# A change to a kernel

A Trainium2 kernel in raw Bass. Each change is traced through the code before it is run; then its result is given, and at the end why.

## The inputs

From the reference program:

~~~python
kernel_name = 'mk_early_fusion_d1_tok_img768_r4_2a2ab4'
~~~

The reference program's inputs, by name, type and shape:

~~~text
x: float32 [32, 3, 96, 96]
txt: float32 [32, 128, 192]
L0_tok_ln1_g: float32 [768]
L0_tok_ln1_b: float32 [768]
L0_tok_W_lin: float32 [768, 192]
L0_tok_b_lin: float32 [192]
L0_tok_ln2_g: float32 [192]
L0_tok_ln2_b: float32 [192]
L0_tok_pos_embedding: float32 [1, 37, 192]
L0_tok_cls_token: float32 [1, 1, 192]
L0_attn_Wq: float32 [192, 192]
L0_attn_bq: float32 [192]
L0_attn_Wk: float32 [192, 192]
L0_attn_bk: float32 [192]
L0_attn_Wv: float32 [192, 192]
L0_attn_bv: float32 [192]
L0_ffn_ln1_g: float32 [192]
L0_ffn_ln1_b: float32 [192]
L0_ffn_in_w: float32 [576, 192]
L0_ffn_in_b: float32 [576]
L0_ffn_out_w: float32 [192, 192]
L0_ffn_out_b: float32 [192]
L0_ffn_mlp_w1: float32 [192, 768]
L0_ffn_mlp_b1: float32 [768]
L0_ffn_mlp_w2: float32 [768, 192]
L0_ffn_mlp_b2: float32 [192]
L0_ffn_ln2_g: float32 [192]
L0_ffn_ln2_b: float32 [192]
L0_ffn_gate_w: float32 [4, 192]
L0_ffn_gate_b: float32 [4]
L0_ffn_exp_w1: float32 [4, 192, 768]
L0_ffn_exp_b1: float32 [4, 768]
L0_ffn_exp_w2: float32 [4, 768, 192]
L0_ffn_exp_b2: float32 [4, 192]
~~~

## The kernel

This version passes the check below. Parts that the changes do not touch are left out, as marked.

~~~python
from contextlib import ExitStack
import numpy as np
import concourse.bass as bass
from concourse import mybir
F32 = mybir.dt.float32
F32R = mybir.dt.float32r
ALU = mybir.AluOpType
ACT = mybir.ActivationFunctionType
AX_X = mybir.AxisListType.X
P = 128
B = 32
NPATCH = 36
NIMG = NPATCH + 1
NTXT = 128
S = NIMG + NTXT
D = 192
DA = D + 1
PD = 768
HID = 768
NH = 12
HD = D // NH
NE = 4
NF = NE + 1
PAIRS = B // 2
KP = PD // P
KH = HID // P
# ... lines 27 to 29 left out
TB = 120
TG = 4
GT = TB * TG
GROUPS = B * S // GT
assert GROUPS * GT == B * S
PXW = NTXT + 64 + S
TILE_OF = (0, 2, 1)
HEAD_SCALE = float(HD) ** -0.5
class Steps:
    def __init__(self, sem, eng):
        self.sem, self.eng, self.base, self.k = sem, eng, 0, 0
    def at(self, base):
        self.base, self.k = base, 0
    def link(self, ins):
        self.k += 1
        ins.then_inc(self.sem, 1)
        self.eng.wait_ge(self.sem, self.base + self.k)
    def link_aggregate(self, ins, pad):
        self.link(ins)
        self.eng.memset(pad, 0.0)
def build_program(nc, a, out):
    ctx = ExitStack()
    def sem(name):
        return ctx.enter_context(nc.semaphore(name))
    def sb(stack, name, shape, dt=F32):
        return stack.enter_context(nc.sbuf_tensor(name, shape, dt))
    h1d = nc.dram_tensor("h1_scratch", [B, S, D], F32, kind="Internal").ap()
    x1d = nc.dram_tensor("x1_scratch", [B, S, D], F32, kind="Internal").ap()
    PS = ctx.enter_context(nc.psum_tensor("PS", [P, 8, 512], F32))
# ... lines 59 to 119 left out
    two = ctx
    w1r = sb(two, "w1r", [P, NF, 4, HID], F32R)
    w2r = sb(two, "w2r", [P, NF, KH, 2 * D], F32R)
    b2r = sb(two, "b2r", [33, NF, D], F32R)
    ones33 = sb(two, "ones33", [33, TB], F32R)
    onesf = sb(two, "onesf", [33, TB])
    b1c = sb(two, "b1c", [P, NF, KH])
    g2c = sb(two, "g2c", [P, 2])
    b2c = sb(two, "b2c", [P, 2])
    b2rep = sb(two, "b2rep", [P, 2, P])
    gwr = sb(two, "gwr", [P, 4, NE], F32R)
    gbb = sb(two, "gbb", [P, NE])
    tri = sb(two, "tri", [P, NE, NE])
    raw = ExitStack()
    rw1 = sb(raw, "rw1", [P, 2, 2, HID])
    rw2 = sb(raw, "rw2", [P, 2, KH, D])
    rb2 = sb(raw, "rb2", [1, NF, D])
    gwf = sb(raw, "gwf", [P, 2, NE])
    raw.close()
    X = sb(two, "X", [TB, TG, D])
    HH = sb(two, "HH", [TB, TG, D])
# ... lines 141 to 149 stand in the diff
    st2 = sb(two, "st2", [TB, TG, 6])
    mv2 = sb(two, "mv2", [TB, TG, 2])
    ve2 = sb(two, "ve2", [TB, TG])
    rs2 = sb(two, "rs2", [TB, TG])
    lg = sb(two, "lg", [TB, TG, NE])
    gtm = sb(two, "gtm", [TB, TG, NE, NE])
    eqm = sb(two, "eqm", [TB, TG, NE, NE])
    rank = sb(two, "rank", [TB, TG, NE])
    top = sb(two, "top", [TB, TG])
    ldf = sb(two, "ldf", [TB, TG, NE])
    lex = sb(two, "lex", [TB, TG, NE])
# ... lines 161 to 166 stand in the diff
    setup_ps = sem("setup_ps")
    setup_dve = sem("setup_dve")
    setup_act = sem("setup_act")
    attn_const_ready = sem("attn_const_ready")
    patches_in = sem("patches_in")
    txt_in = sem("txt_in")
    dve_step = sem("dve_step")
    pool_step = sem("pool_step")
    var_ready = sem("var_ready")
    rstd_ready = sem("rstd_ready")
# ... lines 177 to 184 left out
    lin_mat_ready = sem("lin_mat_ready")
# ... lines 186 to 209 left out
    cnT_ready = sem("cnT_ready")
    proj_ps = sem("proj_ps")
    x1_ready = sem("x1_ready")
    x1_stored = sem("x1_stored")
    phase_done = sem("phase_done")
    raw_in = [sem("raw_in0"), sem("raw_in1")]
    vec_in = sem("vec_in")
    bias_ps = sem("bias_ps")
    bias_ready = sem("bias_ready")
# ... lines 219 to 224 stand in the diff
    gate_ps = sem("gate_ps")
    ldiff_ready = sem("ldiff_ready")
    lexp_ready = sem("lexp_ready")
    up_ps = sem("up_ps")
    gelu_ready = sem("gelu_ready")
    hid_ready = sem("hid_ready")
    down_ps = sem("down_ps")
    down_read = sem("down_read")
    var2_ready = sem("var2_ready")
    rstd2_ready = sem("rstd2_ready")
    z2_ready = sem("z2_ready")
    acc_init = sem("acc_init")
    out_ready = sem("out_ready")
    out_stored = sem("out_stored")
    def probT_views(g):
        u, c = g // 3, g % 3
        t, half = TILE_OF[u // 2], u % 2
        src = PS[:, 4 + g % 2, 0:3 * P]
        dst = PT[:, 3 * half + c, :, :]
# ... lines 244 to 249 stand in the diff
    def bc(ap, n):
        return ap.rearrange("(o d) -> o d", o=1).to_broadcast([n, ap.shape[-1]])
    @block.sync
    def _(sp):
        count = [0]
        def const(dst, src):
            sp.dma_start(dst, src).then_inc(const_in, 16)
            count[0] += 1
        sp.wait_ge(zeroed, 6)
        def load_pair(i):
            for b in range(2):
                sp.dma_start(XP[64 * b + 1:64 * b + NIMG, :],
                             a["patches"][bass.ds(2 * i + b, 1)].rearrange("o n d -> (o n) d")).then_inc(patches_in, 16)
            sp.dma_start(H[:, 0:2, :], a["txt"][bass.ds(2 * i, 2)].rearrange("b p d -> p b d")).then_inc(txt_in, 16)
# ... lines 264 to 294 left out
        def store_tile(i, src, dst, done):
            sp.dma_start(dst[bass.ds(2 * i, 2), NIMG:S, :].rearrange("b p d -> p b d"), src[:, 0:2, :]).then_inc(done, 16)
            for b in range(2):
                sp.dma_start(dst[bass.ds(2 * i + b, 1), 0:NIMG, :].rearrange("o n d -> (o n) d"),
                             src[64 * b:64 * b + NIMG, 2, :]).then_inc(done, 16)
        def pair(i, more):
            sp.wait_ge(h1_ready, i + 1)
            store_tile(i, H1, h1d, h1_stored)
            if more:
                load_pair(i + 1)
        def x1_store(i):
            sp.wait_ge(x1_ready, i + 1)
            store_tile(i, X1, x1d, x1_stored)
        pair(0, True)
        with sp.Fori(0, PAIRS - 2) as i:
# ... lines 310 to 315 left out
        def vec(dst, src):
            sp.dma_start(dst, src).then_inc(vec_in, 16)
            nvec[0] += 1
        sp.wait_ge(phase_done, 4)
        sp.wait_ge(h1_stored, PAIRS * 48 + 1)
        sp.wait_ge(x1_stored, PAIRS * 48 + 1)
        def load_raw(f):
# ... lines 323 to 325 left out
            sp.dma_start(rw1[:, f % 2, 0, :], w1[0:P, :]).then_inc(s, 16)
            for r in range(2):
                sp.dma_start(rw1[64 * r:64 * r + 64, f % 2, 1, :], w1[P:D, :]).then_inc(s, 16)
            sp.dma_start(rw2[:, f % 2, :, :], w2.rearrange("(k p) d -> p k d", p=P)).then_inc(s, 16)
        load_raw(0)
        vec(b1c[:, 0, :], a["mlp_b1"])
        vec(b1c[:, 1:NF, :], a["exp_b1"])
# ... lines 333 to 335 left out
                vec(g[64 * r:64 * r + 64, 1:2], a[name][P:D].rearrange("(p o) -> p o", o=1))
        vec(rb2[0:1, 0, :], a["mlp_b2"].rearrange("(o d) -> o d", o=1))
        vec(rb2[0:1, 1:NF, :], a["exp_b2"].rearrange("(o e) d -> o e d", o=1))
        vec(gwf[:, 0, :], a["gate_wT"][0:P, :])
        for r in range(2):
            vec(gwf[64 * r:64 * r + 64, 1, :], a["gate_wT"][P:D, :])
        vec(gbb[:, :], bc(a["gate_b"], P))
        load_raw(1)
        for f in range(2, NF):
# ... lines 345 to 367 stand in the diff
    def _(pool):
        nc.gpsimd.memset(XP[:, :], 0.0).then_inc(zeroed, 1)
        nc.gpsimd.memset(g2m[:, :], 0.0).then_inc(zeroed, 1)
        nc.gpsimd.memset(b2m[:, :], 0.0).then_inc(zeroed, 1)
        nc.gpsimd.memset(clsb[:, :], 0.0).then_inc(zeroed, 1)
        nc.gpsimd.memset(wqk[:, :, :, :, :], 0.0).then_inc(zeroed, 1)
        nc.gpsimd.memset(qkb[:, :], 0.0).then_inc(zeroed, 1)
        nc.gpsimd.memset(ident[:, :], 0.0).then_inc(ident_ready, 1)
        pool.wait_ge(ident_ready, 1)
        nc.gpsimd.affine_select(out=ident[:, :], in_=ident[:, :], compare_op=ALU.not_equal, fill=1.0, base=0,
# ... lines 378 to 385 left out
        def rstd(base, k, n):
            pool.wait_ge(var_ready, base + k)
            nc.gpsimd.tensor_tensor(rs[:, k - 1, 0:n], ve[:, k - 1, 0:n], eps_half[:, 0:n], ALU.pow).then_inc(rstd_ready, 1)
        def pre(j, x1_before):
            for k, n in ((1, 1), (2, 1), (3, 3), (4, 3), (5, 3)):
                rstd(j * 5, k, n)
            pool.wait_ge(u_ready, j + 1)
            if x1_before is not None:
                pool.wait_ge(x1_ready, x1_before)
            for t in range(3):
                last = nc.gpsimd.tensor_tensor(UB[:, t, :], U[:, t, :], ob[:, :], ALU.add)
            last.then_inc(ub_ready, 1)
        pre(0, None)
        with pool.Fori(0, PAIRS - 1) as i:
# ... lines 400 to 415 stand in the diff
            return nc.scalar.activation(dst, src, ACT.Copy, scale=scale)
        act.wait_ge(setup_ps, 1)
        copy(AT[:, 0, :], PS[:, 0, 0:DA], float(D) ** -0.5)
        copy(AT[0:65, 1, :], PS[0:65, 0, DA:2 * DA], float(D) ** -0.5).then_inc(setup_act, 1)
        act.wait_ge(setup_ps, 4)
        copy(vbT[:, 0, :], PS[:, 5, 0:P])
        copy(vbT[0:64, 1, :], PS[0:64, 5, P:2 * P]).then_inc(setup_act, 1)
        def transposed(dst, bank, rows, ready):
            copy(dst[:, 0, :, :], PS[:, bank, 0:2 * D].rearrange("p (b c) -> p b c", b=2))
            copy(dst[0:rows, 1, :, :], PS[0:rows, bank + 1, 0:2 * D].rearrange("p (b c) -> p b c", b=2)).then_inc(ready, 1)
        def exps(i, u):
# ... lines 427 to 429 left out
            for c in range(3):
                for r in range(2):
                    to = r * (NTXT + 64)
                    last = nc.scalar.activation(PX[:, u % 2, c, to:to + S], PS[:, 2 * (u % 2) + r, c * S:(c + 1) * S], ACT.Exp,
                                                bias=nb[:, u, 3 * r + c:3 * r + c + 1], scale=HEAD_SCALE)
            last.then_inc(prob_ready, 1)
        def probsT(i, *gs):
            for g in gs:
                act.wait_ge(probT_ps, i * 18 + g + 1)
                copy(*probT_views(g)).then_inc(probT_act_ready, 1)
        def xnT(j):
            act.wait_ge(xnT_ps, j + 1)
            copy(XNT[:, 0:4, :], PS[:, 6, :].rearrange("p (k c) -> p k c", k=4))
            copy(XNT[:, 4:6, :], PS[:, 7, 0:2 * P].rearrange("p (k c) -> p k c", k=2)).then_inc(xnT_ready, 1)
# ... lines 444 to 446 left out
        def lin_mat(j, step):
            dst, w = ((GS, DA), (T1, D), (PM, D))[step]
            for b in range(2):
                act.wait_ge(lin_mat_ps, j * 6 + 2 * step + b + 1)
                copy(dst[:, b, 0, 0:w], PS[:, 6 + b, 0:w])
                copy(dst[0:65, b, 1, 0:w], PS[0:65, 6 + b, w:2 * w]).then_inc(lin_mat_ready, 1)
# ... lines 453 to 455 left out
        def qk(j, ms):
            for m in ms:
# ... lines 458 to 466 left out
        def contextsT(i, b):
            act.wait_ge(ctxT_ps, i * 2 + b + 1)
            src = PS[:, 2 * b, 0:2 * D].rearrange("p (c q) -> p c q", c=2)
            copy(CT[:, 0:2, P * b:P * b + P], src[:, :, 0:P])
            copy(CT[:, 0:2, 2 * P + 64 * b:2 * P + 64 * b + 64], src[:, :, P:D]).then_inc(ctxT_ready, 1)
        def normedT(i):
            act.wait_ge(cnT_ps, i + 1)
            copy(CNT[:, 0, :], PS[:, 0, 0:3 * P])
            copy(CNT[0:64, 1, :], PS[0:64, 1, 0:3 * P]).then_inc(cnT_ready, 1)
        def body(i, j):
            core, pre = i is not None, j is not None
            core and exps(i, 0)
            pre and xnT(j)
            core and probsT(i, 1)
            core and exps(i, 1)
            core and exps(i, 2)
            core and probsT(i, 3)
            core and probsT(i, 5, 7)
            core and exps(i, 3)
# ... lines 486 to 493 stand in the diff
            core and probsT(i, 13)
            core and contextsT(i, 0)
            core and probsT(i, 15, 17)
            core and contextsT(i, 1)
            pre and zT(j)
            pre and qk(j, (0, 1))
            core and normedT(i)
            pre and qk(j, (2, 3, 4, 5))
        body(None, 0)
        with act.Fori(0, PAIRS - 1) as i:
            body(i, i + 1)
        body(PAIRS - 1, None)
        act.wait_ge(x1_ready, PAIRS)
        nc.scalar.activation(ones33[:, :], ident[0:33, 0:TB], ACT.Copy, scale=0.0, bias=1.0).then_inc(phase_done, 1)
        act.wait_ge(vec_in, NVEC * 16)
        act.wait_ge(phase_done, 4)
        for f in range(NF):
            act.wait_ge(raw_in[f % 2], (f // 2 + 1) * 64)
# ... lines 512 to 536 stand in the diff
        tt, ts, cp = nc.vector.tensor_tensor, nc.vector.tensor_scalar, nc.vector.tensor_copy
        stt = nc.vector.scalar_tensor_tensor
        for j in range(4):
            for r in range(2):
                last = nc.vector.memset(parity[32 * j:32 * j + 32, r:r + 1], float(j % 2 == r))
        steps.link(last)
        dve.wait_ge(const_in, NCONST * 16)
        cp(lnp_rep[:, :, :], lnp_b[:, :].unsqueeze(2).to_broadcast([P, KP, P]))
        cp(fb_rep[:, 0, :], fb[:, 0:1].to_broadcast([P, P]))
        cp(fb_rep[0:64, 1, :], fb[0:64, 1:2].to_broadcast([64, P])).then_inc(setup_dve, 1)
        tt(b2m[:, :], b2m[:, :], clsb[:, :], ALU.add)
        dve.wait_ge(setup_ps, 3)
        tt(lin_bias[:, :], lin_bias[:, :], PS[:, 2, 0:D], ALU.add)
        tt(qkb[:, :], qkb[:, :], PS[:, 3, 0:6], ALU.add)
        tt(vb[:, :], vb[:, :], PS[:, 4, 0:D], ALU.add).then_inc(setup_dve, 1)
# ... lines 552 to 558 left out
        steps.link(tt(ob[:, :], ob[:, :], PS[:, 6, 0:D], ALU.add))
        dve.wait_ge(pool_step, 4)
        tt(qb[:, :, :], qkb[:, :].rearrange("p (c w) -> p c w", w=2)[:, :, 0:1].to_broadcast([P, 3, 2]),
# ... lines 562 to 565 left out
        setup_steps = steps.k
        def stats(j, k, src, n, wide=False):
            for t in range(2 if wide else n):
                last = nc.vector.bn_stats(st[:, k - 1, t, :], src(t))
            steps.link_aggregate(last, pad[:, 0:1])
            for t in range(n):
                last = nc.vector.bn_aggr(mv[:, k - 1, t, :], st[:, k - 1, 0:2, :] if wide else st[:, k - 1, t, :])
            steps.link(last)
            ts(ve[:, k - 1, 0:n], mv[:, k - 1, 0:n, 1], EPS, None, ALU.add).then_inc(var_ready, 1)
        def normed(j, k, src, dst, n):
            dve.wait_ge(rstd_ready, j * 5 + k)
            for t in range(n):
                last = ts(dst(t), src(t), mv[:, k - 1, t, 0:1], rs[:, k - 1, t:t + 1], ALU.subtract, ALU.mult)
# ... lines 579 to 584 left out
        def token_stats(j):
            dve.wait_ge(tok_ps, j + 1)
            steps.link(tt(Y[:, :], PS[:, 6, 0:D], lin_bias[:, :], ALU.add))
            stats(j, 2, lambda t: Y[:, :], 1)
        def tokens(j):
            dve.wait_ge(rstd_ready, j * 5 + 2)
            steps.link(stt(Y2[:, :], Y[:, :], mv[:, 1, 0, 0:1], g2m[:, :], ALU.subtract, ALU.mult))
            steps.link(stt(H[:, 2, :], Y2[:, :], rs[:, 1, 0:1], b2m[:, :], ALU.mult, ALU.add))
# ... lines 593 to 596 left out
        def lin_out(j):
            dve.wait_ge(lin_ps, j + 1)
            dve.wait_ge(h1_stored, j * 48 + 1)
            tt(H1[:, 0:2, :], PS[:, 6, 0:2 * D].rearrange("p (t d) -> p t d", t=2), H[:, 0:2, :], ALU.add)
            tt(H1[:, 2, :], PS[:, 7, 0:D], H[:, 2, :], ALU.add).then_inc(h1_ready, 1)
# ... lines 602 to 611 left out
        def values(j):
            dve.wait_ge(v_ps, j + 1)
            cp(VX[:, 0, :, :, 0:HD], PS[:, 6, 0:2 * D].rearrange("p (b h e) -> p b h e", b=2, h=NH))
            for r in range(2):
                dst = VX[64 * r:64 * r + NIMG, 1, :, :, 0:HD].rearrange("p b (g r) e -> p (b g) r e", r=2)[:, :, r, :]
                src = PS[0:NIMG, 7, 0:2 * D].rearrange("p (g r e) -> p g r e", r=2, e=HD)[:, :, r, :]
                last = cp(dst, src)
            last.then_inc(v_ready, 1)
        def maxima(i, u):
            dve.wait_ge(score_ps, i * 6 + u + 1)
            src = PS[:, 2 * (u % 2):2 * (u % 2) + 2, 0:3 * S].rearrange("p a (s k) -> p a s k", s=3)
            steps.link(nc.vector.tensor_reduce(mx[:, u, :].rearrange("p (a s) -> p a s", a=2), src, AX_X, ALU.max))
            ts(nb[:, u, :], mx[:, u, :], -HEAD_SCALE, None, ALU.mult).then_inc(max_ready, 1)
        def probsT(i, *gs):
            for g in gs:
                dve.wait_ge(probT_ps, i * 18 + g + 1)
                cp(*probT_views(g)).then_inc(probT_dve_ready, 1)
        def contextsT(i):
            dve.wait_ge(ctxT_ps, i * 2 + 2)
            src = PS[:, 1, 0:2 * D].rearrange("p (b q) -> p b q", b=2)
            cp(CT[:, 2, 0:2 * P].rearrange("p (b q) -> p b q", b=2), src[:, :, 0:P])
            cp(CT[:, 2, 2 * P:3 * P].rearrange("p (b q) -> p b q", b=2), src[:, :, P:D]).then_inc(ctxT2_ready, 1)
        def contexts(i):
            for t in range(3):
                dve.wait_ge(ctx_ps, i * 3 + t + 1)
                src = PS[:, 3 + t, 0:NH * 32].rearrange("p (h e) -> p h e", h=NH)
                steps.link(nc.vector.reciprocal(rec[:, t, :], src[:, :, HD]))
                tt(CN[:, t, :].rearrange("p (h e) -> p h e", h=NH), src[:, :, 0:HD],
                   rec[:, t, :].unsqueeze(2).to_broadcast([P, NH, HD]), ALU.mult).then_inc(ctx_ready, 1)
        def x1_out(i):
# ... lines 642 to 644 left out
            tt(X1[:, 0:2, :], PS[:, 2, 0:2 * D].rearrange("p (t d) -> p t d", t=2), UB[:, 0:2, :], ALU.add)
            tt(X1[:, 2, :], PS[:, 3, 0:D], UB[:, 2, :], ALU.add).then_inc(x1_ready, 1)
        def body(i, j):
            core, pre = i is not None, j is not None
            pre and patch_stats(j)
            core and maxima(i, 0)
            pre and patch_normed(j)
            core and values(i)
            core and maxima(i, 1)
            core and probsT(i, 0)
            core and maxima(i, 2)
            core and probsT(i, 2)
            pre and token_stats(j)
            core and probsT(i, 4)
            pre and tokens(j)
            core and maxima(i, 3)
            core and probsT(i, 6)
            pre and lin_in(j)
            core and probsT(i, 8)
# ... lines 664 to 671 stand in the diff
            core and probsT(i, 16)
            core and contextsT(i)
            core and contexts(i)
            core and x1_out(i)
        body(None, 0)
        before = steps.base + steps.k
        N_STEPS = 22
        with dve.Fori(0, PAIRS - 1) as i:
            steps.at(before + i * N_STEPS)
            body(i, i + 1)
            assert steps.k == N_STEPS, steps.k
        steps.at(before + (PAIRS - 1) * N_STEPS)
        body(PAIRS - 1, None)
        steps.at(steps.base + steps.k)
        dve.wait_ge(x1_stored, PAIRS * 48 + 1)
        dve.wait_ge(h1_stored, PAIRS * 48 + 1)
        steps.link(nc.vector.memset(b2r[:, :, :].bitcast(F32), 0.0))
        cp(comb[:, 0, 0:1], ident[0:TB, 0:1]).then_inc(phase_done, 2)
        dve.wait_ge(phase_done, 4)
        dve.wait_ge(vec_in, NVEC * 16)
        steps.link(cp(b2r[0:1, :, :], rb2[:, :, :]))
        tt(b2r[32:33, :, :], rb2[:, :, :], b2r[0:1, :, :].bitcast(F32), ALU.subtract)
        cp(b2rep[:, :, :], b2c[:, :].unsqueeze(2).to_broadcast([P, 2, P])).then_inc(bias_ready, 1)
        for k in range(2):
            steps.link(ts(gwr[:, 2 * k, :], gwf[:, k, :], g2c[:, k:k + 1], None, ALU.mult))
            stt(gwr[:, 2 * k + 1, :], gwf[:, k, :], g2c[:, k:k + 1], gwr[:, 2 * k, :].bitcast(F32), ALU.mult, ALU.subtract)
        for f in range(NF):
            dve.wait_ge(hi_ready, f + 1)
            for k in range(2):
                hi = w1r[:, f, 2 * k, :].bitcast(F32)
                if f:
                    stt(w1r[:, f, 2 * k + 1, :], rw1[:, f % 2, k, :], g2c[:, k:k + 1], hi, ALU.mult, ALU.subtract)
                else:
                    tt(w1r[:, f, 2 * k + 1, :], rw1[:, f % 2, k, :], hi, ALU.subtract)
            tt(w2r[:, f, :, D:2 * D], rw2[:, f % 2, :, :], w2r[:, f, :, 0:D].bitcast(F32), ALU.subtract).then_inc(lo_ready, 1)
        dve.wait_ge(bias_ps, NE + 2)
        tt(b1c[:, 1:NF, :], b1c[:, 1:NF, :], PS[:, 0, 0:NE * KH].rearrange("p (e k) -> p e k", e=NE), ALU.add)
        tt(gbb[:, :], gbb[:, :], PS[:, 1, 0:NE], ALU.add).then_inc(bias_ready, 1)
        cp(den[:, 0:1], ident[0:TB, 0:1]).then_inc(hid_ready, 3)
# ... lines 711 to 747 stand in the diff
            steps.link_aggregate(last, pad[:, 0:1])
            for t in range(TG):
# ... lines 750 to 762 stand in the diff
                lj = lg[:, t, :].unsqueeze(1).to_broadcast([TB, NE, NE])
                le = lg[:, t, :].unsqueeze(2).to_broadcast([TB, NE, NE])
                tt(gtm[:, t, :, :], lj, le, ALU.is_gt)
# ... lines 766 to 771 stand in the diff
            steps.link(nc.vector.tensor_reduce(rank[:, :, :], gtm[:, :, :, :], AX_X, ALU.add))
            dve.wait_ge(lexp_ready, n + 1)
            steps.link(stt(gex[:, :, :], rank[:, :, :], 2.0, lex[:, :, :], ALU.is_lt, ALU.mult))
# ... lines 775 to 790 stand in the diff
            return nc.tensor.matmul(o, l, r, start=start, stop=stop)
        def tr(o, x, rows=P):
            return nc.tensor.transpose(o, x, ident[0:rows, 0:rows])
        pe.wait_ge(const_in, NCONST * 16)
        pe.wait_ge(ident_ready, 2)
        for m in range(2):
            for k in range(2):
                last = mm(PS[0:KA[m], 0, m * DA:(m + 1) * DA], wka[0:KD[k], k, P * m:P * m + KA[m]], wqa[0:KD[k], k, :], k == 0, k == 1)
        last.then_inc(setup_ps, 1)
        pe.wait_ge(setup_dve, 1)
        for k in range(KP):
            last = mm(PS[:, 2, 0:D], lnp_rep[:, k, :], wlin[:, k, :], k == 0, k == KP - 1)
        last.then_inc(setup_ps, 1)
        for m in range(6):
            for k in range(2):
                mm(PS[:, 3, m:m + 1], wqk[0:KD[k], k, m, :, :], fb[0:KD[k], k:k + 1], k == 0, k == 1)
        for k in range(2):
            last = mm(PS[:, 4, 0:D], fb_rep[0:KD[k], k, :], wv[0:KD[k], k, :], k == 0, k == 1)
# ... lines 809 to 813 left out
        for k in range(2):
            last = mm(PS[:, 6, 0:D], vbT[0:KD[k], k, :], ow[0:KD[k], k, :], k == 0, k == 1)
        last.then_inc(setup_ps, 1)
        pe.wait_ge(attn_const_ready, 1)
        def transpose_set(x, bank, rows, ps):
            for k in range(2):
                w = rows[k]
                o = PS[0:w, bank + k, 0:2 * D].rearrange("p (b c) -> p b c", b=2)
# ... lines 822 to 825 left out
        def scores(i, u):
# ... lines 827 to 831 left out
            for c in range(3):
                for r in range(2):
                    rows = slice(64 * (u % 2), 64 * (u % 2) + 64)
                    bank, col = 2 * (u % 2) + r, c * S
                    q, k = Q[rows, c, r, :, :], K[rows, c, :, :]
                    spans = ((0, 0, S),) if r == 0 else ((0, P, NIMG), (NIMG, 0, NTXT))
                    for at, key, n in spans:
                        if t < 2:
                            last = mm(PS[:, bank, col + at:col + at + n], q[:, t, 0:P], k[:, t, key:key + n])
                        else:
                            for b in range(2):
                                last = mm(PS[64 * b:64 * b + 64, bank, col + at:col + at + n], q[:, b, P:D], k[:, b, key:key + n])
            last.then_inc(score_ps, 1)
        def transpose_probs(i, u, cs=range(3)):
            for c in cs:
# ... lines 847 to 854 left out
                for slot, col in enumerate((0, PXW - NTXT, NTXT)):
                    last = tr(PS[:, 4 + g % 2, P * slot:P * slot + P], PX[:, u % 2, c, col:col + P])
# ... lines 857 to 864 left out
        def patch_tokens(j):
            pe.wait_ge(xnT_ready, j + 1)
            for k in range(KP):
                last = mm(PS[:, 6, 0:D], XNT[:, k, :], wlin[:, k, :], k == 0, k == KP - 1)
# ... lines 869 to 872 left out
        def lin_gram(j):
            pe.wait_ge(xaT_ready, j + 1)
            for b in range(2):
                for m in range(2):
                    o = PS[0:KA[m], 6 + b, m * DA:(m + 1) * DA]
                    mm(o, XA[:, b, P * m:P * m + KA[m]], XA[:, b, :], True, False)
                    last = mm(o, XA[64 * b:64 * b + NIMG, 2, P * m:P * m + KA[m]], XA[64 * b:64 * b + NIMG, 2, :], False, True)
                last.then_inc(lin_mat_ps, 1)
        def lin_product(j, step):
            for b in range(2):
                pe.wait_ge(lin_mat_ready, j * 6 + 2 * step + b + 1)
                for m in range(2):
                    for k in range(2):
                        l = (GS[0:KA[k], b, k, P * m:P * m + KA[m]], AT[0:KA[k], k, P * m:P * m + KA[m]])[step]
                        r = (wva[0:KA[k], k, :], T1[0:KA[k], b, k, :])[step]
# ... lines 888 to 897 stand in the diff
        def z_T(j):
            pe.wait_ge(z_ready, j + 1)
            transpose_set(Z, 6, KD, zT_ps)
        def queries_keys(j, ms):
            for m in ms:
                if m == 0:
                    pe.wait_ge(zT_ready, j + 1)
                if m >= 2:
                    pe.wait_ge(qk_ready, j * 6 + m - 1)
                for k in range(2):
                    last = mm(PS[:, 6 + m % 2, 0:2 * D], wqk[0:KD[k], k, m, :, :], ZT[0:KD[k], k, :, :], k == 0, k == 1)
                last.then_inc(qk_ps, 1)
        def values(j):
            pe.wait_ge(qk_ready, j * 6 + 6)
            for b in range(2):
                for k in range(2):
                    mm(PS[:, 6, b * D:(b + 1) * D], ZT[0:KD[k], k, b, 0:P], wv[0:KD[k], k, :], k == 0, k == 1)
                for k in range(2):
                    last = mm(PS[0:NIMG, 7, b * D:(b + 1) * D], ZT[0:KD[k], k, b, P:P + NIMG], wv[0:KD[k], k, :], k == 0, k == 1)
            last.then_inc(v_ps, 1)
        def contexts_T(i, b):
# ... lines 919 to 922 left out
            for c in range(3):
                bank, col = (2 * b, c * D) if c < 2 else (1, b * D)
                for k in range(2):
                    for j in range(4):
                        half, r = j // 2, j % 2
                        rows = slice(0, P) if k == 0 else slice(64 * r, 64 * r + NIMG)
                        last = mm(PS[32 * j:32 * j + 32, bank, col:col + D], VX[rows, k, b, 4 * c + j, :],
                                  PT[rows, 3 * half + c, r if k == 0 else 2, D * b:D * b + D], k == 0, k == 1)
# ... lines 931 to 944 left out
        def project(i):
            pe.wait_ge(cnT_ready, i + 1)
            for t in range(3):
                o = PS[:, 2, t * D:(t + 1) * D] if t < 2 else PS[:, 3, 0:D]
                for k in range(2):
                    last = mm(o, CNT[0:KD[k], k, P * t:P * t + P], ow[0:KD[k], k, :], k == 0, k == 1)
            last.then_inc(proj_ps, 1)
        def body(i, j):
            core, pre = i is not None, j is not None
# ... lines 954 to 956 left out
            pre and patches_T(j, core)
# ... lines 958 to 960 left out
            pre and patch_tokens(j)
# ... lines 962 to 968 left out
            pre and tokens_T(j)
            core and transpose_probs(i, 3, (2,))
            pre and lin_gram(j)
            pre and lin_product(j, 0)
            pre and lin_product(j, 1)
            pre and lin_tokens(j)
# ... lines 975 to 979 left out
            pre and z_T(j)
            core and contexts(i)
            pre and queries_keys(j, (0, 1))
            core and normed_T(i)
            pre and queries_keys(j, (2, 3, 4, 5))
            core and project(i)
        body(None, 0)
        with pe.Fori(0, PAIRS - 1) as i:
# ... lines 988 to 991 left out
        for f in range(NF):
            pe.wait_ge(raw_in[f % 2], (f // 2 + 1) * 64)
            if f == 0:
                for k in range(2):
                    last = mm(PS[:, 1, 0:NE], b2rep[0:KD[k], k, :], gwf[0:KD[k], k, :], k == 0, k == 1)
                last.then_inc(bias_ps, 1)
                continue
            for m in range(KH):
                c = (f - 1) * KH + m
                for k in range(2):
                    last = mm(PS[:, 0, c:c + 1], rw1[0:KD[k], f % 2, k, P * m:P * m + P], b2c[0:KD[k], k:k + 1], k == 0, k == 1)
            last.then_inc(bias_ps, 2 if f == NF - 1 else 1)
        pe.wait_ge(lo_ready, NF)
        pe.wait_ge(bias_ready, 2)
        pe.wait_ge(out_stored, 1)
        def transpose_group(x, ps):
            for t in range(TG):
# ... lines 1009 to 1061 stand in the diff
    "ln2_g": "L0_tok_ln2_g", "ln2_b": "L0_tok_ln2_b", "pos": "L0_tok_pos_embedding", "cls": "L0_tok_cls_token",
    "Wq": "L0_attn_Wq", "bq": "L0_attn_bq", "Wk": "L0_attn_Wk", "bk": "L0_attn_bk", "bv": "L0_attn_bv",
    "f1_g": "L0_ffn_ln1_g", "f1_b": "L0_ffn_ln1_b", "in_b": "L0_ffn_in_b", "out_b": "L0_ffn_out_b",
    "mlp_w1": "L0_ffn_mlp_w1", "mlp_b1": "L0_ffn_mlp_b1", "mlp_w2": "L0_ffn_mlp_w2", "mlp_b2": "L0_ffn_mlp_b2",
    "f2_g": "L0_ffn_ln2_g", "f2_b": "L0_ffn_ln2_b", "gate_b": "L0_ffn_gate_b",
    "exp_w1": "L0_ffn_exp_w1", "exp_b1": "L0_ffn_exp_b1", "exp_w2": "L0_ffn_exp_w2", "exp_b2": "L0_ffn_exp_b2",
}
_TRANSPOSED = {"WvT": "L0_attn_Wv", "in_wT": "L0_ffn_in_w", "out_wT": "L0_ffn_out_w", "gate_wT": "L0_ffn_gate_w"}
def kernel(**inputs):
    import numpy as _np
# ... lines 1072 to 1091 left out
~~~

## The check

Each version is built for the chip and then run in the instruction-level simulator with its race detector on. The run must end, and the outputs must be finite and agree with the reference within bounds. A version can fail by a data race, a semaphore race, a deadlock, NaN or inf, wrong values, a read of memory that it has not written, or a refusal by the build. The simulator fills memory that was never written with NaN and refuses most reads of bytes that still belong to an earlier tile.

## Change 1, to the kernel above

~~~diff
--- before.py
+++ after.py
@@ -141,9 +141,9 @@
     ACC = sb(two, "ACC", [TB, TG, D])
     X2 = sb(two, "X2", [TB, TG, D])
     Z2 = sb(two, "Z2", [TB, TG, D])
-    XH = sb(two, "XH", [P, GT], F32R)
-    XL = sb(two, "XL", [P, GT], F32R)
-    XS = sb(two, "XS", [P, GT], F32R)
+    XH = sb(two, "XH", [P, 2, GT], F32R)
+    XL = sb(two, "XL", [P, 2, GT], F32R)
+    XS = sb(two, "XS", [P, 2, GT], F32R)
     GF = sb(two, "GF", [P, 3, GT])
     GH = sb(two, "GH", [P, 2, KH, GT], F32R)
     GL = sb(two, "GL", [P, 2, KH, GT], F32R)
@@ -161,6 +161,7 @@
     gex = sb(two, "gex", [TB, TG, NE])
     den = sb(two, "den", [TB, TG])
     comb = sb(two, "comb", [TB, TG, NE])
+    euler = sb(two, "euler", [TB, TG, NE])
     const_in = sem("const_in")
     ident_ready = sem("ident_ready")
     zeroed = sem("zeroed")
@@ -219,6 +220,7 @@
     hi_ready = sem("hi_ready")
     lo_ready = sem("lo_ready")
     x_in = sem("x_in")
+    hh_in = sem("hh_in")
     actT_ps = sem("actT_ps")
     actT_hi = sem("actT_hi")
     actT_ready = sem("actT_ready")
@@ -244,6 +246,12 @@
         if t < 2:
             return dst[:, :, D * t:D * t + P], src.rearrange("p (h q) -> p h q", h=3)
         return dst.rearrange("p h (b q) -> p h b q", b=2)[:, :, :, P:D], src.rearrange("p (h b q) -> p h b q", h=3, b=2)
+    UPS = NF * KH
+    DOWNS = NF * TG
+    HALF = (range(KH // 2), range(KH // 2, KH))
+    HID_PLACE = (1, 0, 0, 1, 0)
+    def order(more):
+        return (1, 0, 2, 3, 4) if more else (1, 2, 3, 4)
     block = ctx.enter_context(nc.Block())
     NCONST = 49
     NVEC = 14
@@ -345,23 +353,31 @@
             sp.wait_ge(lo_ready, f - 1)
             sp.wait_ge(bias_ps, f - 1)
             load_raw(f)
-        def load_group(n):
-            rows = lambda t: t.rearrange("b s d -> (b s) d")[bass.ds(n * GT, GT), :].rearrange("(a p) d -> p a d", p=TB)
-            sp.dma_start(X[:, :, :], rows(x1d)).then_inc(x_in, 16)
-            sp.dma_start(HH[:, :, :], rows(h1d)).then_inc(x_in, 16)
-        def store_group(n):
-            sp.dma_start(out.rearrange("b s d -> (b s) d")[bass.ds(n * GT, GT), :].rearrange("(a p) d -> p a d", p=TB),
-                         ACC[:, :, :]).then_inc(out_stored, 16)
+        def rows(t, n):
+            return t.rearrange("b s d -> (b s) d")[bass.ds(n * GT, GT), :].rearrange("(a p) d -> p a d", p=TB)
+        def load_x(n):
+            sp.dma_start(X[:, :, :], rows(x1d, n)).then_inc(x_in, 16)
+        def load_hh(n):
+            sp.dma_start(HH[:, :, :], rows(h1d, n)).then_inc(hh_in, 16)
+        def group(n, x_load, hh_load):
+            if hh_load:
+                sp.wait_ge(acc_init, n + 1)
+                load_hh(n + 1)
+            if x_load:
+                sp.wait_ge(var2_ready, n + 2)
+                load_x(n + 2)
+            sp.wait_ge(out_ready, n + 1)
+            sp.dma_start(rows(out, n), ACC[:, :, :]).then_inc(out_stored, 16)
         sp.wait_ge(lo_ready, NF)
         sp.wait_ge(bias_ready, 2)
-        load_group(0)
-        with sp.Fori(0, GROUPS - 1) as n:
-            sp.wait_ge(acc_init, n + 1)
-            load_group(n + 1)
-            sp.wait_ge(out_ready, n + 1)
-            store_group(n)
-        sp.wait_ge(out_ready, GROUPS)
-        store_group(GROUPS - 1)
+        load_x(0)
+        load_hh(0)
+        sp.wait_ge(var2_ready, 1)
+        load_x(1)
+        with sp.Fori(0, GROUPS - 2) as n:
+            group(n, True, True)
+        group(GROUPS - 2, False, True)
+        group(GROUPS - 1, False, False)
         sp.wait_ge(out_stored, GROUPS * 16 + 1)
         assert nvec[0] == NVEC, nvec
     @block.gpsimd
@@ -400,16 +416,26 @@
             pre(i + 1, i + 1)
         pool.wait_ge(x1_ready, PAIRS)
         nc.gpsimd.memset(onesf[:, :], 1.0).then_inc(phase_done, 1)
+        nc.gpsimd.memset(euler[:, :, :], float(np.e))
         nc.gpsimd.memset(tri[:, :, :], 1.0).then_inc(pool_step, 1)
         pool.wait_ge(pool_step, 5)
         nc.gpsimd.affine_select(out=tri[:, :, :], in_=tri[:, :, :], compare_op=ALU.is_gt, fill=0.0, base=0,
                                 pattern=[[1, NE], [-1, NE]], channel_multiplier=0).then_inc(pool_step, 1)
         pool.wait_ge(pool_step, 6)
-        with pool.Fori(0, GROUPS) as n:
+        def rstd2(n):
             pool.wait_ge(var2_ready, n + 1)
             nc.gpsimd.tensor_tensor(rs2[:, :], ve2[:, :], eps_half[0:TB, 0:TG], ALU.pow).then_inc(rstd2_ready, 1)
+        def gates_and_acc(n):
+            pool.wait_ge(ldiff_ready, n + 1)
+            nc.gpsimd.tensor_tensor(lex[:, :, :], euler[:, :, :], ldf[:, :, :], ALU.pow).then_inc(lexp_ready, 1)
+            pool.wait_ge(hh_in, n * 16 + 16)
             pool.wait_ge(out_stored, n * 16 + 1)
             nc.gpsimd.tensor_tensor(ACC[:, :, :], X2[:, :, :], HH[:, :, :], ALU.add).then_inc(acc_init, 1)
+        rstd2(0)
+        with pool.Fori(0, GROUPS - 1) as n:
+            gates_and_acc(n)
+            rstd2(n + 1)
+        gates_and_acc(GROUPS - 1)
     @block.scalar
     def _(act):
         def copy(dst, src, scale=1.0):
@@ -486,8 +512,8 @@
             core and probsT(i, 9)
             pre and xaT(j)
             core and probsT(i, 11)
+            pre and lin_mat(j, 0)
             core and exps(i, 4)
-            pre and lin_mat(j, 0)
             pre and lin_mat(j, 1)
             pre and lin_mat(j, 2)
             core and exps(i, 5)
@@ -512,25 +538,31 @@
             for k in range(2):
                 nc.scalar.activation(w1r[:, f, 2 * k, :], rw1[:, f % 2, k, :], ACT.Copy, scale=(g2c[:, k:k + 1] if f else 1.0))
             copy(w2r[:, f, :, 0:D], rw2[:, f % 2, :, :]).then_inc(hi_ready, 1)
-        def split_high(i, q):
-            act.wait_ge(actT_ps, i * 2 + q + 1)
-            copy(XH[:, :], PS[:, 0, 0:GT])
-            copy(XS[0:64, :], PS[0:64, 1, 0:GT]).then_inc(actT_hi, 1)
-        def gelus(n, slot):
-            for m in range(KH):
-                q = slot * KH + m
-                act.wait_ge(up_ps, n * (NF * KH) + q + 1)
-                act.wait_ge(hid_ready, n * (NF * KH) + q + 1)
-                nc.scalar.activation(GF[:, q % 3, :], PS[:, 2 + q % 2, 0:GT], ACT.Gelu,
+        def split_high(n, which):
+            act.wait_ge(actT_ps, n * 2 + which + 1)
+            copy(XH[:, which, :], PS[:, 0, 0:GT])
+            copy(XS[0:64, which, :], PS[0:64, 1, 0:GT]).then_inc(actT_hi, 1)
+        def gelus(base, slot, ms=range(KH)):
+            for m in ms:
+                act.wait_ge(up_ps, base + m + 1)
+                act.wait_ge(hid_ready, base + m + 1)
+                nc.scalar.activation(GF[:, m % 3, :], PS[:, 2 + m % 2, 0:GT], ACT.Gelu,
                                      bias=b1c[:, slot, m:m + 1], scale=1.0).then_inc(gelu_ready, 1)
-        with act.Fori(0, GROUPS) as n:
-            split_high(n, 0)
-            gelus(n, 0)
-            split_high(n, 1)
-            act.wait_ge(ldiff_ready, n + 1)
-            nc.scalar.activation(lex[:, :, :], ldf[:, :, :], ACT.Exp).then_inc(lexp_ready, 1)
-            for slot in range(1, NF):
-                gelus(n, slot)
+        def group(n, more):
+            gelus(n * UPS + KH, 1, HALF[0])
+            if more:
+                split_high(n + 1, 0)
+            gelus(n * UPS + KH, 1, HALF[1])
+            for at, slot in list(enumerate(order(more)))[1:]:
+                gelus(n * UPS + KH + at * KH, slot)
+            if more:
+                split_high(n + 1, 1)
+        split_high(0, 0)
+        gelus(0, 0)
+        split_high(0, 1)
+        with act.Fori(0, GROUPS - 1) as n:
+            group(n, True)
+        group(GROUPS - 1, False)
     @block.vector
     def _(dve):
         steps = Steps(dve_step, dve)
@@ -664,8 +696,8 @@
             core and maxima(i, 4)
             core and probsT(i, 10)
             pre and lin_out(j)
+            core and probsT(i, 12)
             core and maxima(i, 5)
-            core and probsT(i, 12)
             pre and u_stats(j, j if core else None)
             core and probsT(i, 14)
             pre and z_out(j)
@@ -711,37 +743,31 @@
         cp(den[:, 1:2], ident[0:TB, 0:1]).then_inc(gelu_ready, 2)
         cp(den[:, 2:3], ident[0:TB, 0:1]).then_inc(down_read, 4)
         cp(den[:, 3:4], ident[0:TB, 0:1]).then_inc(out_stored, 1)
-        def split_low(n, q):
-            dve.wait_ge(actT_hi, n * 2 + q + 1)
-            tt(XL[:, :], PS[:, 0, 0:GT], XH[:, :].bitcast(F32), ALU.subtract)
-            tt(XS[64:P, :], PS[0:64, 1, 0:GT], XS[0:64, :].bitcast(F32), ALU.subtract).then_inc(actT_ready, 1)
-        def hidden(n, slot):
-            for m in range(KH):
-                q = slot * KH + m
-                dve.wait_ge(gelu_ready, n * (NF * KH) + q + 1 + 2)
-                steps.link(cp(GH[:, slot % 2, m, :], GF[:, q % 3, :]))
-                tt(GL[:, slot % 2, m, :], GF[:, q % 3, :], GH[:, slot % 2, m, :].bitcast(F32), ALU.subtract).then_inc(hid_ready, 1)
-        def accumulate(n, slot):
+        def split_low(n, which):
+            dve.wait_ge(actT_hi, n * 2 + which + 1)
+            tt(XL[:, which, :], PS[:, 0, 0:GT], XH[:, which, :].bitcast(F32), ALU.subtract)
+            tt(XS[64:P, which, :], PS[0:64, 1, 0:GT], XS[0:64, which, :].bitcast(F32), ALU.subtract).then_inc(actT_ready, 1)
+        def hidden(base, slot, ms=range(KH)):
+            for m in ms:
+                dve.wait_ge(gelu_ready, base + m + 1 + 2)
+                steps.link(cp(GH[:, HID_PLACE[slot], m, :], GF[:, m % 3, :]))
+                tt(GL[:, HID_PLACE[slot], m, :], GF[:, m % 3, :], GH[:, HID_PLACE[slot], m, :].bitcast(F32),
+                   ALU.subtract).then_inc(hid_ready, 1)
+        def accumulate(base, slot):
             for t in range(TG):
-                dve.wait_ge(down_ps, n * (NF * TG) + slot * TG + t + 1)
+                dve.wait_ge(down_ps, base + t + 1)
                 w = comb[:, t, slot - 1:slot]
                 steps.link(stt(ACC[:, t, :], PS[0:TB, 4 + t, 0:D], w, ACC[:, t, :], ALU.mult, ALU.add))
                 last = stt(ACC[:, t, :], PS[0:TB, 4 + t, D:2 * D], w, ACC[:, t, :], ALU.mult, ALU.add)
                 last.then_inc(down_read, 1)
                 if slot == NF - 1 and t == TG - 1:
-                    dve.wait_ge(down_read, (n + 1) * (NF * TG) + 4)
+                    dve.wait_ge(down_read, base + TG + 4)
                     cp(den[:, 0:1], den[:, 1:2]).then_inc(out_ready, 1)
-        first = steps.base + steps.k
-        N2 = 59
-        with dve.Fori(0, GROUPS) as n:
-            steps.at(first + n * N2)
-            split_low(n, 0)
-            hidden(n, 0)
+        def mlp_out(base):
             for t in range(TG):
-                dve.wait_ge(down_ps, n * (NF * TG) + t + 1)
+                dve.wait_ge(down_ps, base + t + 1)
             steps.link(tt(X2[:, :, :], PS[0:TB, 4:8, 0:D], X[:, :, :], ALU.add))
-            last = tt(X2[:, :, :], PS[0:TB, 4:8, D:2 * D], X2[:, :, :], ALU.add)
-            steps.link(last)
+            steps.link(tt(X2[:, :, :], PS[0:TB, 4:8, D:2 * D], X2[:, :, :], ALU.add))
             cp(den[:, 0:1], X2[:, 0, 0:1]).then_inc(down_read, 4)
             for t in range(TG):
                 last = nc.vector.bn_stats(st2[:, t, :], X2[:, t, :])
@@ -750,13 +776,14 @@
                 last = nc.vector.bn_aggr(mv2[:, t, :], st2[:, t, :])
             steps.link(last)
             ts(ve2[:, :], mv2[:, :, 1], EPS, None, ALU.add).then_inc(var2_ready, 1)
+        def x2_normed(n):
             dve.wait_ge(rstd2_ready, n + 1)
             for t in range(TG):
                 last = ts(Z2[:, t, :], X2[:, t, :], mv2[:, t, 0:1], rs2[:, t:t + 1], ALU.subtract, ALU.mult)
             last.then_inc(z2_ready, 1)
-            split_low(n, 1)
+        def gate_logits(n):
             dve.wait_ge(gate_ps, n + 1)
-            steps.link(tt(lg[:, :, :], PS[0:TB, 1, 0:TG * NE].rearrange("p (t e) -> p t e", t=TG),
+            steps.link(tt(lg[:, :, :], PS[0:TB, 0, GT:GT + TG * NE].rearrange("p (t e) -> p t e", t=TG),
                           gbb[0:TB, :].unsqueeze(1).to_broadcast([TB, TG, NE]), ALU.add))
             nc.vector.tensor_reduce(top[:, :], lg[:, :, :], AX_X, ALU.max)
             for t in range(TG):
@@ -766,6 +793,7 @@
                 last = tt(eqm[:, t, :, :], lj, le, ALU.is_equal)
             steps.link(last)
             tt(ldf[:, :, :], lg[:, :, :], top[:, :].unsqueeze(2).to_broadcast([TB, TG, NE]), ALU.subtract).then_inc(ldiff_ready, 1)
+        def gate_weights(n):
             steps.link(tt(eqm[:, :, :, :], eqm[:, :, :, :],
                           tri[0:TB, :, :].unsqueeze(1).to_broadcast([TB, TG, NE, NE]), ALU.mult))
             steps.link(tt(gtm[:, :, :, :], gtm[:, :, :, :], eqm[:, :, :, :], ALU.add))
@@ -775,16 +803,46 @@
             steps.link(nc.vector.tensor_reduce(den[:, :], gex[:, :, :], AX_X, ALU.add))
             steps.link(nc.vector.reciprocal(den[:, :], den[:, :]))
             steps.link(tt(comb[:, :, :], gex[:, :, :], den[:, :].unsqueeze(2).to_broadcast([TB, TG, NE]), ALU.mult))
-            hidden(n, 1)
-            hidden(n, 2)
+        def group(n, more):
+            up = lambda slot: n * UPS + KH + order(more).index(slot) * KH
+            down = lambda slot: n * DOWNS + TG + order(more).index(slot) * TG
+            gate_logits(n)
+            hidden(up(1), 1, HALF[0])
+            if more:
+                split_low(n + 1, 0)
+            hidden(up(1), 1, HALF[1])
+            gate_weights(n)
+            if more:
+                hidden(up(0), 0)
+            else:
+                hidden(up(2), 2)
             dve.wait_ge(acc_init, n + 1)
-            accumulate(n, 1)
-            hidden(n, 3)
-            accumulate(n, 2)
-            hidden(n, 4)
-            accumulate(n, 3)
-            accumulate(n, 4)
+            accumulate(down(1), 1)
+            if more:
+                hidden(up(2), 2)
+                mlp_out(down(0))
+            hidden(up(3), 3)
+            if more:
+                x2_normed(n + 1)
+            accumulate(down(2), 2)
+            hidden(up(4), 4)
+            if more:
+                split_low(n + 1, 1)
+            accumulate(down(3), 3)
+            accumulate(down(4), 4)
+        split_low(0, 0)
+        hidden(0, 0)
+        mlp_out(0)
+        x2_normed(0)
+        split_low(0, 1)
+        first = steps.base + steps.k
+        N2 = 59
+        with dve.Fori(0, GROUPS - 1) as n:
+            steps.at(first + n * N2)
+            group(n, True)
             assert steps.k == N2, steps.k
+        steps.at(first + (GROUPS - 1) * N2)
+        group(GROUPS - 1, False)
     @block.tensor
     def _(pe):
         def mm(o, l, r, start=True, stop=True):
@@ -888,10 +946,11 @@
                         last = mm(PS[0:KA[m], 6 + b, m * D:(m + 1) * D], l, r, k == 0, k == 1)
                 last.then_inc(lin_mat_ps, 1)
         def lin_tokens(j):
-            pe.wait_ge(lin_mat_ready, j * 6 + 6)
             for b in range(2):
+                pe.wait_ge(lin_mat_ready, j * 6 + 5 + b)
                 for k in range(2):
                     mm(PS[:, 6, b * D:(b + 1) * D], XAT[0:KA[k], k, b, 0:P], PM[0:KA[k], b, k, :], k == 0, k == 1)
+            for b in range(2):
                 for k in range(2):
                     last = mm(PS[64 * b:64 * b + 64, 7, 0:D], XAT[0:KA[k], k, b, P:D], PM[0:KA[k], b, k, :], k == 0, k == 1)
             last.then_inc(lin_ps, 1)
@@ -1009,53 +1068,70 @@
                 for k in range(2):
                     last = tr(PS[0:KD[k], k, TB * t:TB * t + TB], x[:, t, P * k:P * k + KD[k]], TB)
             last.then_inc(ps, 1)
-        def up(n, slot):
-            for m in range(KH):
-                q = slot * KH + m
-                o = PS[:, 2 + q % 2, 0:GT]
+        def up(base, slot, ms=range(KH)):
+            which = int(slot > 0)
+            xh, xl, xs = XH[:, which, :], XL[:, which, :], XS[:, which, :]
+            for m in ms:
+                o = PS[:, 2 + m % 2, 0:GT]
                 w = w1r[:, slot, :, P * m:P * m + P]
-                pe.wait_ge(gelu_ready, n * (NF * KH) + q + 1)
-                mm(o, w[:, 0, :], XH[:, :], True, False)
-                mm(o, w[:, 0, :], XL[:, :], False, False)
-                mm(o, w[:, 1, :], XH[:, :], False, False)
-                mm(o, w[:, 2, :], XS[:, :], False, False)
-                mm(o, w[0:64, 3, :], XS[0:64, :], False, True).then_inc(up_ps, 1)
-        def down(n, slot):
+                pe.wait_ge(gelu_ready, base + m + 1)
+                mm(o, w[:, 0, :], xh, True, False)
+                mm(o, w[:, 0, :], xl, False, False)
+                mm(o, w[:, 1, :], xh, False, False)
+                mm(o, w[:, 2, :], xs, False, False)
+                mm(o, w[0:64, 3, :], xs[0:64, :], False, True).then_inc(up_ps, 1)
+        def down(base, up_base, slot):
+            place = HID_PLACE[slot]
             for t in range(TG):
                 bank = PS[0:TB, 4 + t, :]
                 if t == 0:
-                    pe.wait_ge(hid_ready, n * (NF * KH) + (slot + 1) * KH + 3)
-                pe.wait_ge(down_read, n * (NF * TG) + slot * TG + t + 1)
+                    pe.wait_ge(hid_ready, up_base + KH + 3)
+                pe.wait_ge(down_read, base + t + 1)
                 for k in range(KH):
-                    mm(bank[:, 0:2 * D], GH[:, slot % 2, k, TB * t:TB * t + TB], w2r[:, slot, k, :], k == 0, False)
-                    mm(bank[:, 0:D], GL[:, slot % 2, k, TB * t:TB * t + TB], w2r[:, slot, k, 0:D], False, False)
+                    mm(bank[:, 0:2 * D], GH[:, place, k, TB * t:TB * t + TB], w2r[:, slot, k, :], k == 0, False)
+                    mm(bank[:, 0:D], GL[:, place, k, TB * t:TB * t + TB], w2r[:, slot, k, 0:D], False, False)
                 mm(bank[:, 0:D], ones33[:, :], b2r[:, slot, :], False, True).then_inc(down_ps, 1)
-        with pe.Fori(0, GROUPS) as n:
-            pe.wait_ge(x_in, n * 32 + 32)
-            transpose_group(X, actT_ps)
-            pe.wait_ge(actT_ready, n * 2 + 1)
-            up(n, 0)
-            down(n, 0)
-            pe.wait_ge(z2_ready, n + 1)
-            transpose_group(Z2, actT_ps)
+        def gate(n):
             pe.wait_ge(actT_ready, n * 2 + 2)
             for t in range(TG):
-                o = PS[0:TB, 1, NE * t:NE * t + NE]
+                o = PS[0:TB, 0, GT + NE * t:GT + NE * t + NE]
                 cols = slice(TB * t, TB * t + TB)
-                mm(o, XH[:, cols], gwr[:, 0, :], True, False)
-                mm(o, XL[:, cols], gwr[:, 0, :], False, False)
-                mm(o, XH[:, cols], gwr[:, 1, :], False, False)
-                mm(o, XS[:, cols], gwr[:, 2, :], False, False)
-                last = mm(o, XS[0:64, cols], gwr[0:64, 3, :], False, True)
+                mm(o, XH[:, 1, cols], gwr[:, 0, :], True, False)
+                mm(o, XL[:, 1, cols], gwr[:, 0, :], False, False)
+                mm(o, XH[:, 1, cols], gwr[:, 1, :], False, False)
+                mm(o, XS[:, 1, cols], gwr[:, 2, :], False, False)
+                last = mm(o, XS[0:64, 1, cols], gwr[0:64, 3, :], False, True)
             last.then_inc(gate_ps, 1)
-            up(n, 1)
-            up(n, 2)
-            down(n, 1)
-            up(n, 3)
-            down(n, 2)
-            up(n, 4)
-            down(n, 3)
-            down(n, 4)
+        def group(n, more):
+            seq = order(more)
+            up_base = lambda slot: n * UPS + KH + seq.index(slot) * KH
+            down_base = lambda slot: n * DOWNS + TG + seq.index(slot) * TG
+            gate(n)
+            up(up_base(1), 1, HALF[0])
+            if more:
+                pe.wait_ge(x_in, n * 16 + 32)
+                pe.wait_ge(ldiff_ready, n + 1)
+                transpose_group(X, actT_ps)
+            up(up_base(1), 1, HALF[1])
+            for before, slot in zip(seq, seq[1:]):
+                if more and slot == 0:
+                    pe.wait_ge(actT_ready, n * 2 + 3)
+                up(up_base(slot), slot)
+                if more and slot == NF - 1:
+                    pe.wait_ge(z2_ready, n + 2)
+                    transpose_group(Z2, actT_ps)
+                down(down_base(before), up_base(before), before)
+            down(down_base(NF - 1), up_base(NF - 1), NF - 1)
+        pe.wait_ge(x_in, 16)
+        transpose_group(X, actT_ps)
+        pe.wait_ge(actT_ready, 1)
+        up(0, 0)
+        down(0, 0, 0)
+        pe.wait_ge(z2_ready, 1)
+        transpose_group(Z2, actT_ps)
+        with pe.Fori(0, GROUPS - 1) as n:
+            group(n, True)
+        group(GROUPS - 1, False)
     ctx.close()
 _RENAMED = {
     "txt": "txt", "lnp_g": "L0_tok_ln1_g", "lnp_b": "L0_tok_ln1_b", "W_lin": "L0_tok_W_lin", "b_lin": "L0_tok_b_lin",
~~~

### Trace

1. The diff, hunk by hunk.
 - `XH`, `XL`, `XS` gain a dimension of 2. `euler` [TB, TG, NE] and semaphore `hh_in` are new.
 - `UPS` = 30, `DOWNS` = 20, `HALF`, `HID_PLACE = (1, 0, 0, 1, 0)` and `order(more)` are new.
 - SP: X and HH loads are separated, and X is loaded two groups ahead.
 - Pool: `euler` memset, `lex` by pow, `rstd2` run one group ahead.
 - ACT: `lin_mat(j, 0)` moves before `exps(i, 4)`. `split_high` and `gelus` are re-pipelined, and Exp goes.
 - DVE: `probsT(i, 12)` moves before `maxima(i, 5)`. Phase two is split into functions, and gate logits are read from bank 0.
 - PE: `lin_tokens` waits per b. `up`, `down`, `gate` and `group` are re-pipelined, with the last group peeled.

2. Sizes. 32·165/480 gives GROUPS = 11. The growth is 3·480·4 = 5760 bytes for XH/XL/XS plus 64 for `euler`. The full total needs the omitted allocations, so no sum is formed. The raw staging is 12288 + 9216 + 3840 + 32 = 25376 bytes; from X it covers the five 3072-byte tiles and most of the 11520 bytes of XH/XL/XS. `euler` lies well beyond that. Whether it overlaps attention buffers depends on omitted lines.

3. SP. `load_x(0)`, then `var2_ready` 1, then `load_x(1)`. Can two X loads share `x_in` in flight? `var2_ready` 1 follows `mlp_out(0)`, which follows PE's `wait_ge(x_in, 16)`, so load 0 has fully landed. In the loop, `load_x(n + 2)` waits `var2_ready` n+2, after the X reads of group n+1. The last load is x 10 at n = 8. `load_hh(n + 1)` waits `acc_init` n+1, after Pool's HH read; `hh_in` has one load in flight. These close.

4. Pool. `euler` is written before the tri memset that raises `pool_step`, in the same per-core order, and `pow` takes a positive base. `ldf` is rewritten only after DVE's `lexp_ready` wait. `X2` is overwritten in `mlp_out(down(0))` after `dve.wait_ge(acc_init, n + 1)`. `rs2` is rewritten after `var2_ready` n+2, which follows `x2_normed(n)` in DVE order. These close.

5. Banks 0 and 1. Gate logits occupy columns 480 to 495 of bank 0. `gate(n)` waits `actT_ready` 2n+2, so both readers of the Z2 transpose are finished. The X transpose for n+1 waits `ldiff_ready` n+1, after the logits are read. The Z2 transpose comes after `actT_ready` 2n+3, waited before `up` of slot 0. XH plane 1 is overwritten only after `actT_ps` of the Z2 transpose, which PE issues after `up` of slot 4. No collision here.

6. Counts for `up`. At n = 0 slot 1 has base 6, slot 0 base 12, slot 2 base 18, slot 4 base 30; the next group begins at 36. Since KH = 6, m%2 and m%3 agree with the global index. `up` chunk q waits `gelu_ready` q+1 with 2 preset, so gelu q−2 is done. Gelu q waits `hid_ready` q+1 with 3 preset, so hidden q−3 is done. `down` with base b waits b+t+1, with 4 preset, so that bank's previous reader is finished. Steps per group: 2 + 30 + 7 + 16 + 4 = 59, equal to `N2`.

7. Does GH/GL double buffering hold for n = 0 to 9? Order (1, 0, 2, 3, 4) gives places 0, 1, 0, 1, 0. DVE runs hidden 1, hidden 0, accumulate 1, hidden 2, mlp_out, hidden 3, accumulate 2, hidden 4. Place 0 is refilled for slot 2 after `accumulate(down(1), 1)` waited all four `down_ps`. Place 1 is refilled for slot 3 after `mlp_out` waited `down` of slot 0. Slot 4 follows accumulate 2, and the next group's slot 1 follows accumulate 4. It closes.

8. And for n = 10? `order(False)` is (1, 2, 3, 4), so the places are 0, 0, 1, 0. DVE takes the else branch: `hidden(up(2), 2)` runs before `accumulate(down(1), 1)`. It writes `GH[:, HID_PLACE[slot], m, :]` with place 0, where slot 1's values lie. PE runs up 1, up 2, then down 1, which reads `GH[:, place, k, ...]` with place 0 as slot 1. Suspicion: does some wait keep slot 2's writes behind down 1?

9. Bases at n = 10: slot 1 is 306, slot 2 is 312. `down` of slot 1 waits `hid_ready` 306 + 6 + 3 = 315, slot 1's six chunks only. Hidden of slot 2, chunk m, waits `gelu_ready` 312 + m + 3, raised by the gelu of that chunk. That gelu waits `up_ps` and `hid_ready`, neither tied to down 1. Nothing makes DVE wait for `down_ps` before these writes.

10. The other direction: PE's `up` of slot 2, chunk 5, waits gelu 3, which waits hidden 0. Chunk 0 of GH and GL is therefore certainly overwritten by slot 2 before down 1 reads it, giving wrong values. Chunks 1 to 5 have no such chain to PE: hidden of chunk 1 is needed only by gelu 4, which PE has not awaited when it starts down 1. So the writes of chunk 1 onward and the matmul reads of down 1 on those bytes have no order in either direction. The engines meet only through semaphores, so this is an unordered write and read of SBUF, on GH and on GL.

11. Remaining slots of the last group: hidden 3 takes place 1 after accumulate 1, and hidden 4 takes place 0 after accumulate 2. Only slots 1 and 2 clash.

12. Deadlock? In the full group PE's down 1 follows up 0 while DVE serves hidden 0 first. T(Z2) waits `z2_ready` n+2 from `x2_normed`, placed before accumulate 2. `mlp_out` needs down 0, which follows up 2, served by hidden 2 just before. In the last group hidden 2 precedes accumulate 1, matching PE. No cycle stands out.

13. `lin_tokens`: b = 0 writes bank 6 after `lin_mat_ready` 6j+5, when ACT has finished its bank 6 copy. Bank 7 is written only after 6j+6. The moved `lin_mat(j, 0)` and `probsT(i, 12)` meet PE lines that are left out, so their pairing is not judged.

14. Weighing. The peeled last group puts slots 1 and 2 in the same GH/GL place while down 1 still has to read it. Chunk 0 is wrong on every schedule. Chunks 1 to 5 are unordered on every schedule, which the race detector should report during the run, before outputs are compared. The forecast is a data race, with wrong values as the second possibility.

Verdict before the run: it fails with a data race (chance of passing: 4 in 100).

### Result

The version failed with a data race.

~~~text
RaceCondition: Single-core race (core 0)
READ(GH) without proper synchronization with prior op WRITE(GH) which is DVE instruction #2758, but this READ is only synchronized with DVE instructions through #2757.
Prior Instruction I-2092 : DVE TensorCopy wait:S[gelu_ready]>=316 out=[dt.float32r@GH_set+480:[[5760, 128], [1, 480]]] in=[dt.float32@GF_set+480:[[1440, 128], [1, 480]]]  update:S[dve_step]++1
Current Instruction I-3882 :  PE Matmult out=[dt.float32@PS_set+2048:[[4096, 120], [1, 384]]] in=[dt.float32r@w2r_set+2688:[[11520, 128], [1, 384]], dt.float32r@GH_set+480:[[5760, 128], [1, 120]]] start_tensor_calc=False stop_tensor_calc=False tile_size=(128, 128) tile_position=(0, 0) 
~~~

## Trying a fix

Steps 8 to 10 found this fault. `GH_set+480` is place 0, chunk 1; the DVE write waiting for 316 is slot 2's (312 + 1 + 3), and `w2r_set+2688` marks the PE read as slot 1's. Last-group places must follow its own order on both engines.

~~~diff
--- before.py
+++ after.py
@@ -250,5 +250,5 @@
     DOWNS = NF * TG
     HALF = (range(KH // 2), range(KH // 2, KH))
-    HID_PLACE = (1, 0, 0, 1, 0)
+    HID_PLACE = ((1, 0, 1, 0, 1), (1, 0, 0, 1, 0))
     def order(more):
         return (1, 0, 2, 3, 4) if more else (1, 2, 3, 4)
@@ -748,9 +748,10 @@
             tt(XL[:, which, :], PS[:, 0, 0:GT], XH[:, which, :].bitcast(F32), ALU.subtract)
             tt(XS[64:P, which, :], PS[0:64, 1, 0:GT], XS[0:64, which, :].bitcast(F32), ALU.subtract).then_inc(actT_ready, 1)
-        def hidden(base, slot, ms=range(KH)):
+        def hidden(base, slot, ms=range(KH), more=True):
+            place = HID_PLACE[more][slot]
             for m in ms:
                 dve.wait_ge(gelu_ready, base + m + 1 + 2)
-                steps.link(cp(GH[:, HID_PLACE[slot], m, :], GF[:, m % 3, :]))
-                tt(GL[:, HID_PLACE[slot], m, :], GF[:, m % 3, :], GH[:, HID_PLACE[slot], m, :].bitcast(F32),
+                steps.link(cp(GH[:, place, m, :], GF[:, m % 3, :]))
+                tt(GL[:, place, m, :], GF[:, m % 3, :], GH[:, place, m, :].bitcast(F32),
                    ALU.subtract).then_inc(hid_ready, 1)
         def accumulate(base, slot):
@@ -816,5 +817,5 @@
                 hidden(up(0), 0)
             else:
-                hidden(up(2), 2)
+                hidden(up(2), 2, more=more)
             dve.wait_ge(acc_init, n + 1)
             accumulate(down(1), 1)
@@ -822,9 +823,9 @@
                 hidden(up(2), 2)
                 mlp_out(down(0))
-            hidden(up(3), 3)
+            hidden(up(3), 3, more=more)
             if more:
                 x2_normed(n + 1)
             accumulate(down(2), 2)
-            hidden(up(4), 4)
+            hidden(up(4), 4, more=more)
             if more:
                 split_low(n + 1, 1)
@@ -1081,6 +1082,6 @@
                 mm(o, w[:, 2, :], xs, False, False)
                 mm(o, w[0:64, 3, :], xs[0:64, :], False, True).then_inc(up_ps, 1)
-        def down(base, up_base, slot):
-            place = HID_PLACE[slot]
+        def down(base, up_base, slot, more=True):
+            place = HID_PLACE[more][slot]
             for t in range(TG):
                 bank = PS[0:TB, 4 + t, :]
@@ -1121,6 +1122,6 @@
                     pe.wait_ge(z2_ready, n + 2)
                     transpose_group(Z2, actT_ps)
-                down(down_base(before), up_base(before), before)
-            down(down_base(NF - 1), up_base(NF - 1), NF - 1)
+                down(down_base(before), up_base(before), before, more)
+            down(down_base(NF - 1), up_base(NF - 1), NF - 1, more)
         pe.wait_ge(x_in, 16)
         transpose_group(X, actT_ps)
~~~

In the last group slots 1 to 4 now take places 0, 1, 0, 1. Slot 3 refills place 0 after `accumulate(down(1), 1)`, and slot 4 refills place 1 after `accumulate(down(2), 2)`. Writer and reader use the same table, full groups keep their places, and no wait, count or allocation changes. What remains is a fault in the rest of the last group or in the compared outputs, which the race may have hidden. Chance of passing: 91 in 100.

The patched version passed the check.

The run confirms that the repeated place was the fault, and nothing else fails the check once it is gone; the patched version was not run on a chip. The patch cures it: it adds no wait and gives up neither an overlap nor a part of the change. Putting DVE's `hidden` of slot 2 behind `accumulate` of slot 1 would also need PE's `down` of slot 1 before the last chunk of `up` of slot 2, or both engines would stall. No hunk was tested alone.

## Why change 1 failed

The deciding rule is the code's: a place may be refilled only after its reader has been awaited. The original kernel also ran `hidden(n, 2)` before `accumulate(n, 1)`, but `slot % 2` kept the two slots in different places. A chip would be harmed as well: chunk 0 is overwritten before `down` of slot 1 reads it, on every schedule.

The trace in hindsight. Steps 8 to 10 decided it, and step 11 rightly limited the clash to slots 1 and 2. The patched version keeps the engine order of step 12, the `lin_tokens` split and the moved `lin_mat` and `probsT` of step 13, and the tile growth of step 2, so those doubts are settled for the simulator. Steps 2 (space, `euler` overlap) and 13 (pairing with PE) rested on left-out lines and left them unjudged. The wrong values named second in step 14 were never seen, since the race ended the run first; the patched version passes the comparison.

To carry over. When a pipeline's last iteration is peeled with a shorter stage order, trace the buffer index again for that order, and check that each refill is ordered after the previous reads of that place.
